# A change to a kernel

A Trainium2 kernel in raw Bass. Each change is traced through the code before it is run; then its result is given, and at the end why.

## The inputs

From the reference program:

~~~python
kernel_name = 'mk_prb_d2_jaxref_r4_0341c4'
~~~

The reference program's inputs, by name, type and shape:

~~~text
L0_attn_hidden_states: float32 [1, 4096, 256]
L0_attn_c_attn_w: float32 [256, 768]
L0_attn_c_attn_b: float32 [768]
L0_attn_c_proj_w: float32 [256, 256]
L0_attn_c_proj_b: float32 [256]
L0_ffn_kernel: bfloat16 [256, 256]
L0_ffn_input_scale: float32 [1]
L0_ffn_kernel_scale: float32 [1]
L0_ffn_bias: bfloat16 [256]
L1_attn_Wqkv: float32 [256, 768]
L1_attn_Wproj: float32 [256, 256]
L1_ffn_n1_w: float32 [256]
L1_ffn_n2_w: float32 [256]
L1_ffn_wq: float32 [256, 256]
L1_ffn_wk: float32 [256, 256]
L1_ffn_wv: float32 [256, 256]
L1_ffn_wo: float32 [256, 256]
L1_ffn_qn_w: float32 [16]
L1_ffn_kn_w: float32 [16]
L1_ffn_gate_w: float32 [4, 256]
L1_ffn_e0_up: float32 [512, 256]
L1_ffn_e0_down: float32 [256, 512]
L1_ffn_e1_w1: float32 [512, 256]
L1_ffn_e1_w2: float32 [512, 256]
L1_ffn_e1_down: float32 [256, 512]
L1_ffn_e2_l1: float32 [512, 256]
L1_ffn_e2_l2: float32 [512, 512]
L1_ffn_e2_l3: float32 [512, 512]
L1_ffn_e2_l4: float32 [256, 512]
L1_ffn_e3_down: float32 [256, 256]
L1_ffn_e3_up: float32 [512, 256]
L1_ffn_e3_out: float32 [256, 512]
~~~

## The kernel

This version passes the check below. Parts that the changes do not touch are left out, as marked.

~~~python
from contextlib import ExitStack
import numpy as np
import concourse.bass as bass
from concourse import mybir
F32 = mybir.dt.float32
BF16 = mybir.dt.bfloat16
F16 = mybir.dt.float16
U32 = mybir.dt.uint32
F32R = mybir.dt.float32r
ALU = mybir.AluOpType
ACT = mybir.ActivationFunctionType
AX = mybir.AxisListType
P = 128
TOKENS, DIM = 4096, 256
HEADS, HEAD_DIM = 16, 16
STRIP = 512
STRIPS = TOKENS // STRIP
BLOCKS = STRIP // P
DC = DIM // P
GROUP = 4
GROUPS = HEADS // GROUP
GCOL = 32
# ... lines 23 to 27 left out
PAIRS = GROUP // 2
SCALE = HEAD_DIM ** -0.5
STRIDE = 8
NSTR = TOKENS // STRIDE
# ... lines 32 to 60 left out
def _build(nc, ctx, d, out):
# ... lines 62 to 73 left out
    v_d = [scratch(f"v_scratch{a}", (GROUPS, TOKENS, GROUP * GCOL)) for a in range(3)]
# ... lines 75 to 99 left out
    with ExitStack() as st1:
# ... lines 101 to 144 left out
        def embed_sp():
# ... lines 146 to 161 left out
            for s in range(STRIPS):
# ... lines 163 to 168 left out
                for g in range(GROUPS):
                    dst = v_d[0][g, s * STRIP:(s + 1) * STRIP, :].rearrange("(b p) n -> p b n", p=P)
                    sp.dma_start(dst, ves[s % 2][:, :, g * GROUP * GCOL:(g + 1) * GROUP * GCOL]).then_inc(v_stored[s % 2], 16)
# ... lines 172 to 177 left out
        def embed_pe():
# ... lines 179 to 189 left out
            for s in range(STRIPS):
                high_low = xt[s % 2]
                pe.wait_ge(xt_split, s + 1)
                for b in range(BLOCKS):
                    tok = slice(b * P, (b + 1) * P)
# ... lines 195 to 280 left out
        def embed_dve():
# ... lines 282 to 350 left out
            for s in range(STRIPS):
                vt = ves[s % 2]
                for half in range(2):
# ... lines 354 to 356 left out
                    for i in range(2):
                        b = 2 * half + i
                        dve.tensor_tensor(
                            vt[:, b, :].rearrange("p (h n) -> p h n", n=GCOL)[:, :, 0:HEAD_DIM],
# ... lines 361 to 377 left out
                    m.then_inc(part_low_set, 1)
                if s + 1 < STRIPS:
                    low(s + 1)
                for half in range(2):
                    y = ys[half]
                    dve.wait_ge(y_copied, 2 * s + half + 1)
                    chain.then(dve.tensor_tensor(y[:], y[:], bias8[:].unsqueeze(1).broadcast_to([P, 2, DIM]), ALU.add))
                    chain.settle()
                    dve.wait_ge(based, s + 1)
                    x_half = xs[s % 3][:, 2 * half:2 * half + 2, :]
                    dve.tensor_tensor(x_half, x_half, y[:], ALU.add).then_inc(summed, 1)
                if s + 1 < STRIPS:
                    quantise(s + 1)
        def embed_pool():
            pool.memset(ones[:], 1.0).then_inc(ones_filled, 1)
            for tile in ves:
                pool.memset(tile[:], 1.0).then_inc(ones_set, 1)
            def base(s):
                pool.wait_ge(normed, s + 1)
                x = xs[s % 3]
                for b in range(BLOCKS):
                    m = pool.tensor_tensor(x[:, b, :], x[:, b, :], bproj[:], ALU.add)
                m.then_inc(based, 1)
            pool.wait_ge(weights_in, 7 * 16)
            base(0)
            for s in range(STRIPS):
                if s + 1 < STRIPS:
                    base(s + 1)
        embed_sp()
        embed_pe()
        embed_act()
        embed_dve()
        embed_pool()
        stage_end([(gemm8_done, 2 * STRIPS), (y_copied, 2 * STRIPS), (summed, 2 * STRIPS), (part_low_set, 2 * STRIPS), (ones_stored, 16),
                   (v_stored[0], 64 * 4), (v_stored[1], 64 * 4), (parts_stored, 32 * STRIPS),
                   (base_stored[0], 16 * 3), (base_stored[1], 16 * 3), (base_stored[2], 16 * 2)])
    queries_in, ao_stored = [sem(f"queries_in{i}") for i in range(8)], [sem(f"aos_stored{i}") for i in range(2)]
    pv_copied, negated = sem("pv_copied"), sem("negated")
    def attend(jobs, stage, splits, past):
        sparse = jobs == (0,)
        held = 4 if sparse else 8
        groups = [(a, g) for a in jobs for g in range(GROUPS)]
        units = [(a, g, j if n % 2 == 0 else STRIPS - 1 - j) for n, (a, g) in enumerate(groups) for j in range(STRIPS)]
        sizes = [NSTR // P + 1 if sparse else BLOCKS * (j + 1) for _, _, j in units]
        ends = list(np.cumsum(sizes).tolist())
        total = ends[-1]
        def tiles_of(n):
            j = units[n][2]
            if sparse:
                return [("strided", 2 * i + odd, b) for i in range(PAIRS) for b in range(BLOCKS) for odd in range(2)] + [
                    ("local", odd, b) for b in range(0, BLOCKS, 2) for odd in range(2)]
            return [(kc, 2 * i + odd, b) for kc in range(j + 1) for i in range(PAIRS) for b in range(BLOCKS) for odd in range(2)]
        def lead(n):
            if sparse:
                return sizes[0] + 2
            if n >= len(units) - STRIPS:
                return sizes[n] + 4
            return min(max(sizes) + 4, 10 + int((2 * BLOCKS * (ends[n] - sizes[n])) ** 0.5))
        order = []
        ahead = [(n, t) for n in range(len(units)) for t in tiles_of(n)]
        at = 0
        def emit_tiles(goal):
            nonlocal at
            while at < min(goal, len(ahead)):
                n, tile = ahead[at]
                first_tile = at == 0 or ahead[at - 1][0] != n
                if first_tile:
                    order.append(("queries", n + 1, None))
                order.append(("tile", n, tile))
                of_unit = at - 4 * (ends[n] - sizes[n])
                if of_unit == 5 and n >= 1:
                    order.append(("hand", n - 1, None))
                at += 1
                if at == 4 * ends[n]:
                    order.append(("negate", n, None))
                    if n == len(units) - 1:
                        order.append(("hand", n, None))
        for n in range(len(units)):
            emit_tiles(4 * (ends[n] - sizes[n] + lead(n)))
            emit_tiles(4 * ends[n] + 6)
# ... lines 458 to 473 stand in the diff
            if kind in ("tile", "hand", "out"):
                side_at[kind, n, what] = len(side_at)
        with ExitStack() as st:
            keys_in, values_in, str_in = ([sem(f"{k}_{stage}_in{i}") for i in range(2)] for k in ("keys", "values", "strided"))
            first_keys_in = sem(f"first_keys_{stage}_in")
            masks_in, bias_set = sem(f"masks_{stage}_in"), sem(f"after_bias_{stage}_set")
            side_filled, side_freed = sem(f"side_filled_{stage}"), sem(f"side_freed_{stage}")
            scored, exp_done, weighed = (sem(f"{k}_{stage}") for k in ("scored", "exp_done", "weighed"))
            split_done = sem(f"split_{stage}")
            compacted = sem("strided_keys_set") if sparse else None
            keys = [sbuf(st, f"keys_{stage}_{i}", [P, PAIRS, TOKENS], F32R) for i in range(2)]
            values = [sbuf(st, f"values_{stage}_{i}", [P, TOKENS // P, GROUP * GCOL]) for i in range(2)]
            queries = [sbuf(st, f"queries_{stage}_{i}", [P, PAIRS, STRIP], F32R) for i in range(held)]
            probs = [sbuf(st, f"probs_{stage}_{i}", [P, 2, STRIP]) for i in range(6)]
            maxes = [sbuf(st, f"maxes_{stage}_{i}", [P, GROUP * BLOCKS, STRIPS]) for i in range(2)]
            neg = sbuf(st, f"neg_{stage}", [P, GROUP * BLOCKS])
            neg_parts = [sbuf(st, f"neg_parts_{stage}_{i}", [P, 2, MROWS, PAIRS, BLOCKS], F32R) for i in range(2)]
            neg_rows = [sbuf(st, f"neg_rows_{stage}_{i}", [MROWS * GROUP * BLOCKS, P], F32R) for i in range(2)]
            outs = [sbuf(st, f"outs_{stage}_{i}", [P, STRIP]) for i in range(2)]
            recips = [sbuf(st, f"recips_{stage}_{i}", [P, BLOCKS, GROUP]) for i in range(2)]
            aos = [sbuf(st, f"aos_{stage}_{i}", [P, BLOCKS, GROUP * HEAD_DIM]) for i in range(2)]
            masks = []
            masked_scores = [sbuf(st, f"masked_scores_{stage}_{i}", [P, STRIP]) for i in range(2)]
            if not sparse:
                causal_add = sbuf(st, "causal_add", [P, STRIP], BF16)
                eye2 = sbuf(st, "eye2_bf", [P, 2, P], BF16)
                tri_key2 = sbuf(st, "tri_key2", [P, 2, P], BF16)
                halves = [(eye2, "c_ident_bf"), (tri_key2, "c_tri_key")]
            if sparse:
                after_add = sbuf(st, "after_add", [P, 2 * NSTR - P // STRIDE], F16)
                str_keys = [sbuf(st, f"str_keys_{i}", [P, PAIRS, NSTR], F32R) for i in range(2)]
                str_values = [sbuf(st, f"str_values_{i}", [P, NSTR // P, GROUP * GCOL]) for i in range(2)]
                mask_q = sbuf(st, "mask_q", [P, P // STRIDE], F16)
                eye2 = sbuf(st, "eye2_h", [P, 2, P], F16)
                mask_k2 = sbuf(st, "mask_k2", [P, 2, 2 * P * STRIDE - STRIP], F16)
                after_bias = sbuf(st, "after_bias", [P, 1])
                tri0_q2 = sbuf(st, "tri0_q2", [P, 2, P], F16)
                tri0_k2 = sbuf(st, "tri0_k2", [P, 2, P], F16)
                masks = [(mask_q, "c_mask_q")]
                halves = [(eye2, "c_ident_h"), (mask_k2, "c_mask_k"), (tri0_q2, "c_tri0_q"), (tri0_k2, "c_tri0_k")]
            mask_loads = len(masks) + 2 * len(halves) + 4
            def load_keys(queue, group, tokens, loaded):
                a, g = groups[group]
                for odd in range(2):
                    for i, (_, part) in enumerate(TERMS):
                        src = parts_d[a][part][DIM + g * GROUP * HEAD_DIM:DIM + (g + 1) * GROUP * HEAD_DIM, tokens]
                        first_row = odd * HALF + i * HEAD_DIM
                        queue.dma_start(keys[group % 2][first_row:first_row + HEAD_DIM, :, tokens].bitcast(F32),
                                        src.rearrange("(h o e) t -> o e h t", o=2, e=HEAD_DIM)[odd]).then_inc(loaded, 16)
            def load_values(queue, group):
                a, g = groups[group]
                queue.dma_start(values[group % 2][:], v_d[a][g].rearrange("(b p) n -> p b n", p=P)).then_inc(values_in[group % 2], 16)
                if sparse:
                    queue.dma_start(str_values[group % 2][:], v_d[a][g].rearrange("(c p e) n -> p c e n", p=P, e=STRIDE)
                                    [:, :, STRIDE - 1, :]).then_inc(str_in[group % 2], 16)
            def attend_sp():
                def load_queries(n):
                    a, g, j = units[n]
                    if n >= held:
                        sp.wait_ge(weighed, ends[n - held])
                    for odd in range(2):
                        for i, (part, _) in enumerate(TERMS):
                            src = parts_d[a][part][g * GROUP * HEAD_DIM:(g + 1) * GROUP * HEAD_DIM, j * STRIP:(j + 1) * STRIP]
                            first_row = odd * HALF + i * HEAD_DIM
                            sp.dma_start(queries[n % held][first_row:first_row + HEAD_DIM, :, :].bitcast(F32),
                                         src.rearrange("(h o e) t -> o e h t", o=2, e=HEAD_DIM)[odd]).then_inc(queries_in[n % 8], 16)
                def load_split(i):
                    tiles, loaded, chunks = splits
                    src, high, _ = chunks[i]
                    if i >= 2:
                        sp.wait_ge(split_done, i - 1)
                    sp.dma_start(tiles[i % 2][:, 0:high.shape[1]], src).then_inc(loaded[i % 2], 16)
                for tile, name in masks:
                    sp.dma_start(tile[:], d[name]).then_inc(masks_in, 16)
                for tile, name in halves:
                    for odd in range(2):
                        sp.dma_start(tile[odd * HALF:(odd + 1) * HALF, :, :], d[name][:, 0:tile.shape[2]].rearrange("(a r) n -> r a n", r=HALF)).then_inc(masks_in, 16)
                for tile in keys:
                    for odd in range(2):
                        first_row = odd * HALF + TROWS
                        sp.dma_start(tile[first_row:first_row + MROWS, :, :].bitcast(F32), ones_d).then_inc(masks_in, 16)
                if sparse:
                    load_keys(sp, 0, slice(0, TOKENS), first_keys_in)
                    load_queries(0)
                else:
                    load_keys(sp, 0, slice(0, STRIP), first_keys_in)
                    load_queries(0)
                for kind, n, what in order:
# ... lines 562 to 565 left out
                    elif kind == "hand":
                        sp.wait_ge(side_freed, side_at[kind, n, what] + 1)
# ... lines 568 to 571 left out
                    elif kind == "out":
                        a, g, j = units[n]
                        sp.wait_ge(side_freed, side_at[kind, n, what] + 1)
                        cols = slice(g * GROUP * HEAD_DIM, (g + 1) * GROUP * HEAD_DIM)
                        sp.dma_start(rows_of(ao_d[a], j)[:, :, cols], aos[n % 2][:]).then_inc(ao_stored[n % 2], 16)
            def wait_keys(n):
                group = n // STRIPS
                if group == 0:
                    pe.wait_ge(first_keys_in, 96)
                    if not sparse and n >= 1:
                        pe.wait_ge(keys_in[0], 96)
                else:
                    pe.wait_ge(keys_in[group % 2], 96 * (group // 2 + (1 if group % 2 or not sparse else 0)))
            def attend_pe():
                def rows(h, n):
                    return slice(h % 2 * HALF, h % 2 * HALF + n)
                def add_masks(banks, mask, start, stop):
                    for part in range(2):
                        for odd, bank in banks:
                            own = slice(odd * HALF, (odd + 1) * HALF)
# ... lines 592 to 595 left out
                    return m
                pe.wait_ge(masks_in, 16 * mask_loads)
                for kind, n, what in order:
                    if kind not in ("tile", "hand", "out", "unit", "score", "weigh"):
                        continue
                    a, g, j = units[n]
                    k, q = keys[n // STRIPS % 2], queries[n % held]
                    v = values[n // STRIPS % 2]
                    if kind in ("tile", "hand", "out"):
                        e = side_at[kind, n, what]
                        bank = psum[:, 5 + e % 3, :]
                        if e >= 3:
                            pe.wait_ge(side_freed, e - 2)
                    if kind == "tile":
                        kc, h, b = what
                        if what == tiles_of(n)[0]:
                            pe.wait_ge(queries_in[n % 8], 128 * ((past + n) // 8) + 96)
                            wait_keys(n)
                            if sparse:
                                pe.wait_ge(compacted, 2 * (n // STRIPS + 1))
                        if kc == "strided":
                            m = pe.matmul(bank, q[rows(h, TROWS), h // 2, b * P:(b + 1) * P], str_keys[n // STRIPS % 2][rows(h, TROWS), h // 2, :],
                                          start=True, stop=True)
                        elif kc == "local":
                            add_masks([(h, bank)], tri0_q2, True, False)
                            for i in range(PAIRS):
                                for block in (b, b + 1):
                                    own, col = j * STRIP + block * P, (2 * i + block - b) * P
                                    m = pe.matmul(bank[:, col:col + P], q[rows(h, TROWS), i, block * P:(block + 1) * P],
                                                  k[rows(h, TROWS), i, own:own + P], start=False, stop=(i == PAIRS - 1 and block > b))
                        else:
                            width = (b + 1) * P if kc == j else STRIP
                            m = pe.matmul(bank[:, 0:width], q[rows(h, TROWS), h // 2, b * P:(b + 1) * P],
                                          k[rows(h, TROWS), h // 2, kc * STRIP:kc * STRIP + width], start=True, stop=True)
                        m.then_inc(side_filled, 1)
                    elif kind == "hand":
                        pe.wait_ge(negated, past + n + 1)
                        pe.transpose(bank[0:MROWS * GROUP * BLOCKS, 0:P], neg_parts[n % 2][:].bitcast(F32).rearrange("p o s h b -> p (o s h b)"),
                                     ident[:]).then_inc(side_filled, 1)
                    elif kind == "out":
                        pe.wait_ge(pv_copied, past + n + 1)
                        for b in range(BLOCKS):
                            m = pe.transpose(bank[:, b * P:(b + 1) * P], outs[n % 2][:, b * P:(b + 1) * P], ident[:])
                        m.then_inc(side_filled, 1)
                    elif kind == "unit":
                        pe.wait_ge(queries_in[n % 8], 128 * ((past + n) // 8 + 1))
                    elif kind == "score":
                        m_at, c, h = what
                        i = 2 * m_at + h // 2
                        at2 = 2 * (i % 2)
                        if h % 2 == 0 and i >= 2:
                            pe.wait_ge(exp_done, i - 1)
                        if h % 2 == 0:
                            continue
                        pair = [psum[:, at2, :], psum[:, at2 + 1, :]]
                        if not sparse:
                            diagonal = c >= BLOCKS * j
                            first_col = max(0, c - BLOCKS * j) * P
                            for odd in range(2):
                                own, full = rows(odd, SROWS), pair[odd]
                                m = pe.matmul(full[:, first_col:STRIP], k[own, h // 2, c * P:(c + 1) * P], q[own, h // 2, first_col:STRIP],
                                              start=True, stop=not diagonal)
                            if diagonal:
                                m = add_masks([(odd, full[:, first_col:first_col + P]) for odd, full in enumerate(pair)], tri_key2, False, True)
                        elif c < NSTR // P:
                            before = j * STRIP - c * P * STRIDE
                            partly = -STRIP < before < P * STRIDE
                            for odd in range(2):
                                own, full = rows(odd, SROWS), pair[odd]
                                m = pe.matmul(full, str_keys[n // STRIPS % 2][own, h // 2, c * P:(c + 1) * P], q[own, h // 2, :],
                                              start=True, stop=not partly)
                            if partly:
                                m = add_masks(list(enumerate(pair)), mask_k2[:, :, before:before + STRIP], False, True)
                        else:
                            add_masks(list(enumerate(pair)), tri0_k2, True, False)
                            for b in range(BLOCKS):
                                at = j * STRIP + b * P
                                for odd, full in enumerate(pair):
                                    own = rows(odd, SROWS)
                                    m = pe.matmul(full[:, b * P:(b + 1) * P], k[own, h // 2, at:at + P], q[own, h // 2, b * P:(b + 1) * P],
# ... lines 676 to 683 stand in the diff
                            if n >= 1:
# ... lines 685 to 703 stand in the diff
                        act.wait_ge(first_keys_in, 96)
                        act.wait_ge(masks_in, 16 * mask_loads)
                    else:
                        act.wait_ge(keys_in[group % 2], 96 * (group // 2 + group % 2))
                    if group >= 2:
                        act.wait_ge(weighed, ends[STRIPS * (group - 1) - 1])
                    for odd in range(2):
                        own = slice(odd * HALF, odd * HALF + SROWS)
                        act.activation(str_keys[group % 2][own, :, :], keys[group % 2][own, :, STRIDE - 1::STRIDE].bitcast(F32),
                                       ACT.Copy).then_inc(compacted, 1)
                if sparse:
                    compact(0)
                    act.wait_ge(bias_set, 1)
                for n, (a, g, j) in enumerate(units):
                    if sparse and n % STRIPS == STRIPS - 3 and n // STRIPS + 1 < len(groups):
                        compact(n // STRIPS + 1)
                    for c in range(sizes[n]):
                        m_at = ends[n] - sizes[n] + c
                        first_col = 0 if sparse else max(0, c - BLOCKS * j) * P
                        hidden = sparse and c < NSTR // P and j * STRIP - c * P * STRIDE <= -STRIP
                        extra = {"bias": after_bias[:, 0:1]} if hidden else {}
                        for half in range(2):
                            i = 2 * m_at + half
                            at2 = 2 * (i % 2)
                            act.wait_ge(scored, i + 1)
                            if i >= 6 and half == 0:
                                act.wait_ge(weighed, m_at - 2)
                            act.activation(probs[i % 6][:, :, first_col:STRIP], psum[:, at2:at2 + 2, first_col:STRIP],
                                           ACT.Exp, scale=SCALE, **extra).then_inc(exp_done, 1)
                    act.wait_ge(weighed, ends[n])
                    if n >= 2:
                        act.wait_ge(side_filled, side_at["out", n - 2, None] + 1)
                    act.activation(outs[n % 2][:], psum[:, 4, :], ACT.Copy).then_inc(pv_copied, 1)
            def attend_dve():
                if sparse:
                    dve.memset(after_bias[:], NEG0 * SCALE).then_inc(bias_set, 1)
                    chain.then(dve.memset(after_add[:, 0:NSTR - P // STRIDE], 0.0))
                    chain.then(dve.memset(after_add[:, NSTR:], NEG0))
                    dve.wait_ge(masks_in, 16 * mask_loads)
                    chain.then(dve.tensor_copy(after_add[:, NSTR - P // STRIDE:NSTR], mask_q[:]))
                else:
                    chain.then(dve.memset(causal_add[:], 0.0))
                    chain.settle()
                    chain.then(dve.tensor_copy(causal_add[:, STRIP - P:STRIP], tri_query[:]))
                chain.settle()
                for kind, n, what in order:
                    if kind == "tile":
                        kc, h, b = what
                        a, g, j = units[n]
                        e = side_at[kind, n, what]
                        bank, mx = psum[:, 5 + e % 3, :], maxes[n % 2]
                        dve.wait_ge(side_filled, e + 1)
                        if kc in ("strided", j):
                            width, mask = STRIP, None
                            if kc == "strided":
                                first = (STRIPS * BLOCKS - 1 - BLOCKS * j - b) * P // STRIDE
                                mask = after_add[:, first:first + NSTR]
                            else:
                                width = (b + 1) * P
                                mask = causal_add[:, STRIP - width:STRIP]
                            if e >= 2:
                                dve.wait_ge(side_freed, e - 1)
                            m = dve.tensor_tensor_reduce(out=masked_scores[e % 2][:, 0:width], in0=bank[:, 0:width], in1=mask, scale=1.0, scalar=-3e38,
                                                         op0=ALU.add, op1=ALU.max,
                                                         accum_out=mx[:, h * BLOCKS + b, 0:1] if sparse else mx[:, h * BLOCKS + b, kc:kc + 1])
                        elif kc == "local":
                            m = dve.tensor_reduce(mx[:].rearrange("p (h o b) s -> p o h b s", o=2, b=BLOCKS)[:, h, :, b:b + 2, 1],
                                                  bank.rearrange("p (h b n) -> p h b n", h=PAIRS, b=2), AX.X, ALU.max)
                        else:
                            m = dve.tensor_reduce(mx[:, h * BLOCKS + b, kc:kc + 1], bank, AX.X, ALU.max)
                        m.then_inc(side_freed, 1)
                    elif kind == "negate":
                        a, g, j = units[n]
                        mx, n3 = maxes[n % 2], neg_parts[n % 2]
                        dve.wait_ge(side_freed, side_at["tile", n, tiles_of(n)[-1]] + 1)
                        if n >= 2:
                            dve.wait_ge(side_filled, side_at["hand", n - 2, None] + 1)
                        high = n3[:, :, 0].rearrange("p o h b -> p h o b")
                        low = n3[:, :, 1].rearrange("p o h b -> p h o b")
                        negs = neg[:].rearrange("p (h o b) -> p h o b", o=2, b=BLOCKS)
                        chain.then(dve.tensor_reduce(neg[:], mx[:, :, 0:2 if sparse else j + 1], AX.X, ALU.max, negate=True))
# ... lines 785 to 788 left out
                    elif kind == "hand":
                        e = side_at[kind, n, what]
# ... lines 791 to 793 left out
                        dve.tensor_copy(neg_rows[n % 2][:], psum[0:MROWS * GROUP * BLOCKS, 5 + e % 3, 0:P]).then_inc(side_freed, 1)
                    elif kind == "out":
                        e = side_at[kind, n, what]
# ... lines 797 to 803 left out
                        dve.tensor_tensor(aos[n % 2][:].rearrange("p b (h n) -> p b h n", h=GROUP), turned[:, :, :, 0:HEAD_DIM],
                                          r[:].unsqueeze(3).broadcast_to([P, BLOCKS, GROUP, HEAD_DIM]), ALU.mult).then_inc(side_freed, 1)
            def attend_pool():
                tiles, loaded, chunks = splits
                def load(group):
                    if group == 1:
                        pool.wait_ge(weighed, ends[0])
                    else:
                        pool.wait_ge(weighed, ends[STRIPS * (group - 1) - 1])
                    load_keys(pool, group, slice(0, TOKENS), keys_in[group % 2])
                    load_values(pool, group)
                if not sparse:
                    load_keys(pool, 0, slice(STRIP, TOKENS), keys_in[0])
# ... lines 817 to 831 left out
            stage_end([(side_freed, len(side_at)), (side_filled, len(side_at)), (weighed, total), (pv_copied, past + len(units)),
# ... lines 833 to 836 left out
    attend((0,), "sparse", (stage3, [sem(f"stage3_in{i}") for i in range(2)], [
# ... lines 838 to 840 left out
    with middle_early, ExitStack() as st3:
# ... lines 842 to 882 left out
        parts_order.append((STRIPS - 1, 2))
# ... lines 884 to 897 left out
        for s in range(STRIPS):
            if s + 1 < STRIPS:
                root_order += [("ln", s + 1), ("rms", s + 1)]
            if s >= 1:
                root_order.append(("heads", s - 1))
        root_order.append(("heads", STRIPS - 1))
        root_at = {who: i for i, who in enumerate(root_order)}
        def middle_sp():
# ... lines 906 to 918 left out
            def store_v(s, a):
                sp.wait_ge(v_copied, 8 * s + 4 * a)
                for g in range(GROUPS):
                    dst = v_d[a][g, s * STRIP:(s + 1) * STRIP, :].rearrange("(b p) n -> p b n", p=P)
                    sp.dma_start(dst, ves[a - 1][:, :, g * GROUP * GCOL:(g + 1) * GROUP * GCOL]).then_inc(v_stored[a - 1], 16)
# ... lines 924 to 948 left out
        def middle_pe():
# ... lines 950 to 984 left out
            def project(s, a, weight):
                xt = xts[a - 1]
                pe.wait_ge(x_split, 2 * s + a)
                for b in range(BLOCKS):
                    tok = slice(b * P, (b + 1) * P)
# ... lines 990 to 1109 left out
        def middle_dve():
# ... lines 1111 to 1191 left out
            def make_lows(s, a):
# ... lines 1193 to 1196 left out
                for half in range(2):
                    dve.wait_ge(part_high_set, 2 * k + half + 1)
                    fs = slice(2 * half, 2 * half + 2)
# ... lines 1200 to 1280 left out
    with ExitStack() as st5:
# ... lines 1282 to 1308 left out
        for name, n_in, n_out, first_col in (
                ("e0_down", HID, DIM, MASKED), ("e2_l2", HID, HID, 0), ("e1_down", HID, DIM, MASKED), ("e3_down", DIM, DIM, 0),
                ("e2_l3", HID, HID, 0), ("e3_up", DIM, HID, 0), ("e2_l4", HID, DIM, MASKED), ("e3_out", HID, DIM, MASKED)):
            late_chunks += matrix(st5, name, d["L1_ffn_" + name], n_in, n_out, first_col)
# ... lines 1313 to 1318 left out
        for name, _, _, n_out, _, gate in layers:
            first_h.append(first_h[-1] + n_out * (2 if gate else 1))
            first_g.append(first_g[-1] + n_out)
# ... lines 1322 to 1326 left out
        for s in range(STRIPS):
# ... lines 1328 to 1331 left out
            if s + 1 < STRIPS:
                o_order.append(("router", s + 1, 0))
# ... lines 1334 to 1670 left out
def shape_constants(bf16):
# ... lines 1672 to 1683 left out
    return {
# ... lines 1685 to 1690 left out
        "c_tri0_q": np.tile(key_after.T * NEG0, (1, GROUP)).astype(np.float16),
        "c_mask_q": ((STRIDE * own + STRIDE - 1 > part) * NEG0).astype(np.float16),
        "c_mask_k": ((STRIDE * part + STRIDE - 1 > ahead) * NEG0).astype(np.float16),
        "c_ones": np.ones((MROWS, GROUP, TOKENS), dtype=bf16),
# ... lines 1695 to 1718 left out
~~~

## The check

Each version is built for the chip and then run in the instruction-level simulator with its race detector on. The run must end, and the outputs must be finite and agree with the reference within bounds. A version can fail by a data race, a semaphore race, a deadlock, NaN or inf, wrong values, a read of memory that it has not written, or a refusal by the build. The simulator fills memory that was never written with NaN and refuses most reads of bytes that still belong to an earlier tile. The race detector takes semaphore waits and drains, with what follows from them, as order. Queue order serves between TensorE's matmuls and transposes, except in the row-tile case below; on another engine it does not order a compute instruction's write after an earlier compute instruction's read, whatever the distance. It also counts as data races, when nothing orders them, two engines on one PSUM bank and 32-partition quadrant, reads included; two matmuls from different row tiles of one tiling mode into one bank and quadrant; and two Pool instructions in which different Q7 cores both read or both write the same 16 partitions, the cores being counted from each operand's start partition. A wait on an engine's compute instruction covers its earlier compute instructions. Most reads of SBUF or PSUM bytes last written under another tensor's name are refused, padding included.

## Change 1, to the kernel above

~~~diff
--- before.py
+++ after.py
@@ -458,16 +458,16 @@
             order.append(("unit", n, None))
             for c in range(sizes[n]):
                 m = ends[n] - sizes[n] + c
-                emit_tiles(4 * (m + lead(n)) + 2)
-                for h in range(GROUP):
-                    order.append(("score", n, (m, c, h)))
-                    if n >= 1 and c == 1 and h == 3:
+                for half in range(2):
+                    order.append(("score", n, (m, c, 2 * half)))
+                    order.append(("score", n, (m, c, 2 * half + 1)))
+                    if n >= 1 and c == 1 and half == 1:
                         order.append(("out", n - 1, None))
-                    if h % 2 == 1:
-                        emit_tiles(4 * (m + lead(n)) + (2, 4)[h // 2])
-                if c >= 1:
-                    order.append(("weigh", n, (m - 1, c - 1)))
-            order.append(("weigh", n, (m, c)))
+                    emit_tiles(4 * (m + lead(n)) + 2 * half + 2)
+                    if c >= 1:
+                        order.append(("weigh", n, (m - 1, c - 1, half)))
+            order.append(("weigh", n, (m, c, 0)))
+            order.append(("weigh", n, (m, c, 1)))
         order.append(("out", len(units) - 1, None))
         side_at = {}
         for kind, n, what in order:
@@ -676,8 +676,8 @@
                                                   start=False, stop=(b == BLOCKS - 1))
                         m.then_inc(scored, 1)
                     else:
-                        m_at, c = what
-                        if c == 0:
+                        m_at, c, half = what
+                        if c == 0 and half == 1:
                             pe.wait_ge(values_in[n // STRIPS % 2], 16 * (n // STRIPS // 2 + 1))
                             if sparse:
                                 pe.wait_ge(str_in[n // STRIPS % 2], 16 * (n // STRIPS // 2 + 1))
@@ -685,19 +685,24 @@
                                 pe.wait_ge(pv_copied, past + n)
                         pe.wait_ge(exp_done, 2 * m_at + 2)
                         local = sparse and c == NSTR // P
-                        for b in (range(BLOCKS) if local else (None,)):
+                        first_col = max(half * STRIP // 2 if c else 0, 0 if sparse else (c - BLOCKS * j) * P)
+                        last_col = (half + 1) * STRIP // 2 if c else half * STRIP
+                        if first_col >= last_col:
+                            continue
+                        for b in (range(first_col // P, last_col // P) if local else (None,)):
                             for h in range(GROUP):
                                 own_rows = slice(h * GCOL, (h + 1) * GCOL)
                                 if local:
                                     cols, vt = slice(b * P, (b + 1) * P), v[:, BLOCKS * j + b, own_rows]
                                 elif sparse:
-                                    cols, vt = slice(0, STRIP), str_values[n // STRIPS % 2][:, c, own_rows]
+                                    cols, vt = slice(first_col, last_col), str_values[n // STRIPS % 2][:, c, own_rows]
                                 else:
-                                    cols, vt = slice(max(0, c - BLOCKS * j) * P, STRIP), v[:, c, own_rows]
+                                    cols, vt = slice(first_col, last_col), v[:, c, own_rows]
                                 m = pe.matmul(psum[own_rows, 4, cols], vt, probs[(2 * m_at + h // 2) % 6][:, h % 2, cols],
                                               start=(c == 0), stop=(c == sizes[n] - 1 and b in (None, BLOCKS - 1)),
                                               skip_group_check=True)
-                        m.then_inc(weighed, 1)
+                        if half == 1:
+                            m.then_inc(weighed, 1)
             def attend_act():
                 def compact(group):
                     if group == 0:
~~~

### Trace

1. The diff, in order.
 - Order builder: the leading `emit_tiles(... + 2)` goes. Each chunk becomes two halves: two `score` entries, possibly `out`, an `emit_tiles` to +2 or +4, then a `weigh` entry carrying `half`. Two trailing `weigh` entries replace one.
 - Weigh unpacking: a three-part tuple. The values, strided-values and `pv_copied` waits move under `c == 0 and half == 1`.
 - Weigh body: column bounds `first_col`, `last_col`, a `continue` for empty ranges, and narrower matmuls into PSUM bank 4. `weighed` is incremented only in half 1.

2. Does the order of side work change, with `side_at` and every `side_freed` threshold? The old chunk was: emit to +2, scores 0 and 1, emit to +2 (nothing left), scores 2 and 3, `out` if c = 1, emit to +4. The new one is: scores 0 and 1, emit to +2, weigh half 0, scores 2 and 3, `out` if c = 1, emit to +4, weigh half 1. With weigh and score removed, both give two tiles, then `out`, then two tiles. The two leading `emit_tiles` calls of each unit stay. Thus tile, hand, out, negate and queries entries have the same sequence, and `5 + e % 3` picks the same bank for each. Within PE the +2 tiles merely move behind one score pair.

3. Can that move close a cycle? Tiles wait for `side_freed >= e - 2`, `queries_in`, the keys and, when sparse, `compacted`. A score does not depend on the tiles moved behind it: `emit_tiles(4 * ends[n] + 6)` places all tiles of unit n, plus the tile that brings hand n, before `unit` n; the last unit gets its hand at its final tile. The first score pair waits only for `exp_done`. Moving the tiles after it adds no condition that needs those tiles.

4. Chunk bounds by hand.
 - c = 0, half 0: `first_col` = 0 and `last_col` = 0, so `continue`. Half 1: 0 to 512, the whole bank.
 - Dense c = 5, j = 3: c - 12 is negative, so half 0 is 0 to 256, half 1 is 256 to 512.
 - Dense diagonal, j = 3: c = 12 gives 0:256 and 256:512; c = 13 gives 128:256 and 256:512; c = 14 gives `first_col` 256 in half 0, skipped, then 256:512; c = 15 skips half 0 (384 >= 256) and runs 384:512.
 - j = 0, c = 0 is itself diagonal: c - 0 = 0, full width; c = 1, 2, 3 behave like 13, 14, 15.
 - Sparse c = 1, 2, 3: both halves. Sparse c = 4, local: blocks 0, 1, then 2, 3.
 Together the halves cover exactly the former columns, with no overlap. Half 1 never becomes empty, so `m` there is always a weigh matmul.

5. Do the accumulation flags survive? `start=(c == 0)` occurs only in the single full-width pass of half 1. Per the Trainium skill's PSUM page, a start matmul clears the bits over the whole bank in the quadrants written. Had c = 0 been cut in two, this second clear would be the worry; it is not cut. Each `h` owns its own 32-partition quadrant. From c = 1 on, start is false in both halves and the set bits make them add. The stop flag: dense last chunk 4j + 3 has only half 1; sparse last chunk stops at b = 3, the last block of half 1. Half 0 of the local chunk reaches only b = 1, so nothing stops early.

6. Is bank 4 protected from the ACT copy of the previous unit? ACT reads `psum[:, 4, :]` after `weighed >= ends[n]`, then increments `pv_copied`. The first writer in unit n is c = 0, half 1, which first executes `pe.wait_ge(pv_copied, past + n)`. The skipped half 0 issues no matmul. For n = 1 the wait is past + 1, reached after the copy of unit 0. The guarded write precedes every c >= 1 write in PE order. The values waits sit at the same place, ahead of the first `v` or `str_values` read.

7. Does `weighed` still mean that probs are free? Chunk m_at = 3 writes slots 0 and 1 after `weighed >= 1`. That increment rides on the last half-1 matmul of chunk 0. For m_at = 1 it follows half 0 as well: the TensorE page says matmuls complete in program order, so earlier half-0 reads are covered. One increment per chunk gives `ends[n]` at the unit's end and `total` at the finish, as ACT, SP, Pool and `stage_end` expect.

8. Are probs written before half 0 reads them? Both halves execute `pe.wait_ge(exp_done, 2 * m_at + 2)`, hence both exp instructions of the chunk. Each column half reads all four heads, slots `(2 * m_at) % 6` and the next, so needing both is correct. At c = 13, j = 3, exp wrote 128:512, and half 0 reads 128:256. No unwritten columns are read.

9. Could the earlier exp wait deadlock? In the trip of m, half 0 of chunk m - 1 waits for `exp_done >= 2m`. The exp with index 2m - 1 needs `scored >= 2m`, posted in trip m - 1. The half-0 exp of chunk m - 1 needs `weighed >= m - 3`; chunk m - 2 was weighed in trip m - 1, so that count exists. Score index 2m + 1 then needs `exp_done >= 2m`, the same value. At m = 1: wait for 2, scores 0 and 1 already issued. At the last trip, the trailing weighs need 2m + 2, with both scores of m issued.

10. At a unit boundary, c = 1: weigh half 0 of c = 0 waits for exp of the new unit before `out` n - 1 is queued. ACT reaches that exp after copying unit n - 1, which needs `weighed >= ends[n-1]` (issued) and, for n - 1 >= 2, the fill of `out` n - 3, issued during unit n - 2. That is behind already. Sparse `compact` waits for an earlier group's weighs and keys, which Pool loads after completed weighs. No loop forms.

11. Operands and neighbours: the new slices are 128, 256 or 512 fp32 columns inside one 2 KiB bank, with SBUF values and probs as before. Score matmuls now beside weighs use banks 0 to 3 and tiles banks 5 to 7, so the row-tiled scores never share bank 4. The printed consumers of `order` on SP and DVE act on no weigh entry; lines 562 to 565 are left out. No allocation grows.

12. The riskiest new access is the split accumulation into bank 4, most of all its first write. It is closed by the unsplit c = 0 pass behind `pv_copied`, and by the half-1 `weighed` increment, which covers half 0. Nothing traced leads to a race, a stall or a wrong sum; the forecast is a pass.

Verdict before the run: it passes the check (chance of passing: 95 in 100).

### Result

The version passed the check. It also gave the right result on a Trainium2 chip.

## Why change 1 passed

A near version produced NaN or inf:

~~~text
NonfiniteError: recips_dense_0 has 640 nonfinite elements, 1.953125%
~~~

From that version to this one:

~~~diff
--- before.py
+++ after.py
@@ -678,5 +678,5 @@
                     else:
                         m_at, c, half = what
-                        if c == 0 and half == 0:
+                        if c == 0 and half == 1:
                             pe.wait_ge(values_in[n // STRIPS % 2], 16 * (n // STRIPS // 2 + 1))
                             if sparse:
@@ -686,6 +686,6 @@
                         pe.wait_ge(exp_done, 2 * m_at + 2)
                         local = sparse and c == NSTR // P
-                        first_col = max(half * STRIP // 2, 0 if sparse else (c - BLOCKS * j) * P)
-                        last_col = (half + 1) * STRIP // 2
+                        first_col = max(half * STRIP // 2 if c else 0, 0 if sparse else (c - BLOCKS * j) * P)
+                        last_col = (half + 1) * STRIP // 2 if c else half * STRIP
                         if first_col >= last_col:
                             continue
~~~

The easiest place to break is the first weigh of a unit, in PSUM bank 4. Each head's matmul uses `start=(c == 0)`. The Trainium skill's PSUM page says that a `first_mm` matmul clears the written-bits of the whole 2 KiB bank in the quadrants it writes, not only of its own columns. That rule decides the case.

Here `if c else 0` and `if c else half * STRIP` give chunk 0 an empty half 0 and a half 1 of columns 0 to 512. One start per head covers everything, so both halves of chunk 1 add onto it.

The near version gave chunk 0 columns 0:256 and then 256:512, each with start. The second start cleared the bits of 0:256 and left the data. The next matmul there, from chunk 1 in half 0, overwrote chunk 0's sums, including the softmax denominator from the ones columns. The message names nonfinite elements in `recips_dense_0`. Likely some rows had their large weights in chunk 0 and the rest underflowed to a zero denominator; the message does not show the operand. Its waits at `half == 0` were sound there, and the move to `half == 1` is no part of the repair: in both versions the waits come before the first weigh matmul of the unit.

The trace in hindsight. The forecast was right. Step 5 decided it: it states that the clear covers the whole bank and that chunk 0 "is not cut", and it named a second clear as the worry, which the near version shows. Steps 4 and 6 support it with the bounds and with the `pv_copied` wait before the first write. Recounts of the column ranges, probs slots, `weighed` values and `exp_done` thresholds agree with the code. Step 11 notes that `order` handling at lines 562 to 565 is left out; the pass settles that doubt for the checker, and the chip run gave the right result.

To carry over. When a PSUM accumulation is split by columns within one bank and quadrant and the earlier columns still have matmuls to add, check that only one start matmul is issued there per group, because a second start makes the next matmul on those columns overwrite their sums.
